# A change to a kernel

A Trainium2 kernel in raw Bass. Each change is traced through the code before it is run; then its result is given, and at the end why.

## The inputs

From the reference program:

~~~python
kernel_name = 'mk_gnn_resnorm_d2_gnn_r8_a79f28'
~~~

The reference program's inputs, by name, type and shape:

~~~text
x: float32 [12500, 64]
src: int32 [200000]
dst: int32 [200000]
edge_attr_16: float32 [200000, 16]
edge_attr_32: float32 [200000, 32]
L0_gnn_W_node: float32 [64, 64]
L0_gnn_W_edge: float32 [16, 4]
L0_gnn_attn_src: float32 [4, 16]
L0_gnn_attn_dst: float32 [4, 16]
L0_gnn_ln_gamma: float32 [64]
L0_gnn_ln_beta: float32 [64]
L1_gnn_W1: float32 [160, 128]
L1_gnn_b1: float32 [128]
L1_gnn_W2: float32 [128, 64]
L1_gnn_b2: float32 [64]
L1_gnn_Wn: float32 [64, 64]
L1_gnn_bn: float32 [64]
~~~

## The kernel

This version passes the check below. Parts that the changes do not touch are left out, as marked.

~~~python
from contextlib import ExitStack
import concourse.bass as bass
from concourse import mybir
F32 = mybir.dt.float32
BF16 = mybir.dt.bfloat16
I32 = mybir.dt.int32
ALU = mybir.AluOpType
ACT = mybir.ActivationFunctionType
AX = mybir.AxisListType
P = 128
N, E = 12500, 200000
D, H, HD = 64, 4, 16
F16, F32E = 16, 32
HID = 128
RECV = HID + D
SLOPE, EPS_SOFTMAX, EPS_LN = 0.2, 1e-8, 1e-5
LANE = 1568
NE = P * LANE
NB = 100
NP = P * NB
NC = 10
QUADS = [(0, 4), (4, 8), (8, NC)]
NPC = NC // 2
NK = NB // NC
REAL_Q = N // NB
ROW = D + 2 * H
ZCOL, MCOL = D, D + H
C0 = 32
K0 = LANE // C0
RING0 = 4
G0E = P // F16
C1 = 8
K1 = LANE // C1
RING1 = 4
BANK = 512
LOW = BANK - 1
HIGH = LANE - LOW
G1E = P // F32E
WEIGHT_DMAS_0, WEIGHT_DMAS_1 = 3, 9
XPARTS = 5
SPREAD = 5
TABS = 4
ZERO_COLS = 2048
NOWHERE = 1 << 20
def build(nc, x, xT2, src, dst, e16g, e32g, W_node2, W_nodeT2, attn2, W_edge_bd, W1e_bd, W1n, gamma, beta,
          b1, W2, b2, bn, out):
    table0 = nc.dram_tensor("table0", (NP, ROW), F32).ap()
    dst_term = nc.dram_tensor("dst_term", (NE, H), F32).ap()
    rows0 = nc.dram_tensor("rows0", (NE, ROW), F32).ap()
    table1s = nc.dram_tensor("table1s", (NP, HID), F32).ap()
    table1d = nc.dram_tensor("table1d", (NP, HID), F32).ap()
    recv_term = nc.dram_tensor("recv_term", (NE, HID), F32).ap()
    rows1 = nc.dram_tensor("rows1", (NE, HID), F32).ap()
# ... lines 54 to 59 left out
    rows1_p = rows1.rearrange("(p t) c -> p t c", t=LANE)
    recv_p = recv_term.rearrange("(p t) c -> p t c", t=LANE)
    x_q = x.rearrange("(q b) c -> q b c", b=NB)
    out_q = out.rearrange("(q b) c -> q b c", b=NB)
    with ExitStack() as ctx:
        ctx.enter_context(nc.allow_non_contiguous_dma(reason="one column of the small tables: a few elements"))
        def sb(name, shape, dt=F32):
            return ctx.enter_context(nc.sbuf_tensor(name, shape, dt))
        def sem(name):
            return ctx.enter_context(nc.semaphore(name))
        ps = ctx.enter_context(nc.psum_tensor("ps", [P, 8, 512], F32))
        src_idx = sb("src_idx", [P, LANE], I32)
        same = sb("same", [P, LANE])
# ... lines 73 to 80 left out
        same_segT = sb("same_segT", [P, P])
# ... lines 82 to 86 left out
        w1e_bd = sb("w1e_bd", [P, G1E * HID])
# ... lines 88 to 122 left out
        edge_arena = sb("edge_arena", [P, (RING0 + 2) * C0 * ROW])
        edge_terms = [sb(f"edge_terms{r}", [P, 4, P]) for r in range(4)]
        def part(arena, at, *shape):
            size = 1
            for s in shape:
                size *= s
            flat = arena[:, at:at + size]
            if len(shape) == 1:
                return flat
            if len(shape) == 2:
                return flat.rearrange("p (a b) -> p a b", b=shape[1])
            return flat.rearrange("p (a b c) -> p a b c", b=shape[1], c=shape[2])
        G0 = [part(edge_arena, s * C0 * ROW, C0, ROW) for s in range(RING0)]
        R0 = [part(edge_arena, (RING0 + r) * C0 * ROW, C0, ROW) for r in range(2)]
        W1R = C1 * HID
        G1 = [part(edge_arena, s * W1R, C1, HID) for s in range(RING1)]
        X1 = [part(edge_arena, (RING1 + s) * W1R, C1, HID) for s in range(RING1)]
        H1 = [part(edge_arena, (2 * RING1 + s) * W1R, C1, HID) for s in range(RING1)]
        score = sb("score", [P, C0, H])
        expo = sb("expo", [P, C0, 2 * H])
        wq = sb("wq", [P, C0, 2 * H])
        node_arena = sb("node_arena", [P, 13120])
        dst_i = part(node_arena, 0, LANE).bitcast(I32)
        LW = LANE + 2
# ... lines 147 to 173 left out
        var = part(node_arena, 11706, NC)
        rstd = part(node_arena, 11716, NC)
        big_a = part(node_arena, 4160, H, P)
        big_b = part(node_arena, 4672, H, P)
        big_c = part(node_arena, 5184, H, P)
        mc = part(node_arena, 5696, H)
        RG1 = [part(node_arena, r * NC * HID, NC, HID) for r in range(2)]
        rgT = [part(node_arena, 6560 + j * 4 * P, 4 * P) for j in range(len(QUADS))]
        b2_part = part(node_arena, 0, NB, D)
        fin = [part(node_arena, 2560 + r * NC * D, NC, D) for r in range(2)]
        PAIRS = NB // 2
        weights_in, weights1_in = sem("weights_in"), sem("weights1_in")
        xT_in = [sem(f"xT_in{i}") for i in range(XPARTS)]
# ... lines 187 to 219 left out
        start_ix_ready = sem("start_ix_ready")
        pss_stored, pds_stored, pds_scattered = [sem("pss_st0"), sem("pss_st1")], [sem("pds_st0"), sem("pds_st1")], [sem("pds_sc0"), sem("pds_sc1")]
        lane_recv_in = sem("lane_recv_in")
        lead_in = sem("lead_in")
        ix1_ready = sem("ix1_ready")
        gathered1 = [sem(f"gathered1_{s}") for s in range(RING1)]
        recv_in = [sem(f"recv_in{s}") for s in range(RING1)]
        e32_in = [sem(f"e32_in{s}") for s in range(RING1)]
        edge1_mm, pre_ready, relu_done = sem("edge1_mm"), sem("pre_ready"), sem("relu_done")
        dv1, rows1_ready, recv_used = sem("dv1"), sem("rows1_ready"), sem("recv_used")
        rows1_stored = [sem(f"rows1_stored{s}") for s in range(RING1)]
        carry1_mm, carry1_cp = sem("carry1_mm"), sem("carry1_cp")
        rg1_in, rg1_used, end1_ix_ready = [sem("rg1_in0"), sem("rg1_in1")], sem("rg1_used"), sem("end1_ix_ready")
        sel1_ready, rgT_mm, rgT_ready, agg_mm, agg_used = sem("sel1_ready"), sem("rgT_mm"), sem("rgT_ready"), sem("agg_mm"), sem("agg_used")
        dvf, var1_ready, std1_ready, fin_ready = sem("dvf"), sem("var1_ready"), sem("std1_ready"), sem("fin_ready")
        fin_stored = [sem("fin_stored0"), sem("fin_stored1")]
        block = ctx.enter_context(nc.Block())
        TABG = [min(3, PAIRS - 3 * g) for g in range((PAIRS + 2) // 3)]
        COLS = [(c, min(BANK, LANE + 1 - c)) for c in range(0, LANE + 1, BANK)]
        @block.sync
        def _(sp):
# ... lines 241 to 266 left out
            for c in range(2):
                sp.dma_start(edge_terms[c][:, :, :], e16g[:, 4 * c:4 * c + 4, :]).then_inc(e16_in[c], 16)
            sp.wait_ge(upto_ready, 1)
            sp.dma_start(upto[1:P, 0:1], upto[0:P - 1, NB:NB + 1]).then_inc(wraps_in, 16)
            sp.wait_ge(terms_scattered, 16 * NB)
            sp.dma_start(node_wide[:, 0:LANE * H], dst_term_p).then_inc(terms_in, 16)
            def chunk0(c, slot, it):
                par = slot % 2
                for z in range(2):
                    sp.dma_start(recv_flat[:, bass.ds(c * (2 * ZERO_COLS) + z * ZERO_COLS, ZERO_COLS)],
                                 zeros[:, :]).then_inc(recv_zeroed, 16)
                sp.wait_ge(edge_mm, c + 1)
                if not (isinstance(c, int) and c + 2 >= K0):
                    sp.dma_start(edge_terms[par][:, :, :], e16g[:, bass.ds(c * 4 + 8, 4), :]).then_inc(e16_in[par], 16)
                sp.wait_ge(rows0_ready, c + 2)
                sp.dma_start(rows0_p[:, bass.ds(c * C0, C0), :], R0[par]).then_inc(rows0_stored[par], 16)
# ... lines 283 to 292 left out
            def tables(k, r):
                sp.wait_ge(pss_out, k * NPC + (NPC + 2))
                sp.dma_start(table1s_q[:, bass.ds(k * NC, NC), :], PSs[r]).then_inc(pss_stored[r], 16)
                sp.wait_ge(pds_out, k * NPC + (NPC + 2))
                sp.dma_start(table1d_q[:, bass.ds(k * NC, NC), :], PDs[r]).then_inc(pds_stored[r], 16)
            def node_rows(k, r):
                sp.wait_ge(node0_used, k + 1)
                sp.dma_start(xc[r], x_q[:, bass.ds(k * NC + 2 * NC, NC), :]).then_inc(xh_in[r], 16)
                sp.dma_start(hc[r], table0_q[:, bass.ds(k * NC + 2 * NC, NC), :]).then_inc(xh_in[r], 16)
            node_rows(0, 0)
            with sp.Fori(0, NK // 2 - 2) as it:
                for r in range(2):
                    node_rows(it * 2 + (r + 1), 1 - r)
                    tables(it * 2 + r, r)
            node_rows(NK - 3, 1)
            for k in range(NK - 4, NK):
                tables(k, k % 2)
            for s in range(RING1):
                sp.dma_start(edge_terms[s][:, 0:2, :], e32g[:, 2 * s:2 * s + 2, :]).then_inc(e32_in[s], 16)
            for r in range(2):
                sp.wait_ge(pds_scattered[r], 16 * (NB // 2 + 1))
            for s in range(RING1 - 1):
                sp.dma_start(X1[s], recv_p[:, s * C1:s * C1 + C1, :]).then_inc(recv_in[s], 16)
            sp.wait_ge(recv_used, 1)
            sp.dma_start(X1[3], recv_p[:, 3 * C1:4 * C1, :]).then_inc(recv_in[3], 16)
            def chunk1(c, s, loads):
                if loads:
                    sp.wait_ge(edge1_mm, c + 1)
                    sp.dma_start(edge_terms[s][:, 0:2, :], e32g[:, bass.ds(c * 2 + 2 * RING1, 2), :]).then_inc(e32_in[s], 16)
                    sp.wait_ge(recv_used, c + 2)
                    sp.dma_start(X1[s], recv_p[:, bass.ds(c * C1 + RING1 * C1, C1), :]).then_inc(recv_in[s], 16)
                sp.wait_ge(rows1_ready, c + 2)
                sp.dma_start(rows1_p[:, bass.ds(c * C1, C1), :], H1[s]).then_inc(rows1_stored[s], 16)
            with sp.Fori(0, K1 // RING1 - 1) as it:
                for s in range(RING1):
                    chunk1(it * RING1 + s, s, True)
            for c in range(K1 - RING1, K1):
                chunk1(c, c % RING1, False)
            def store_out(k, r):
                sp.wait_ge(fin_ready, k + 1)
                sp.dma_start(out_q[:, bass.ds(k * NC, NC), :], fin[r][0:REAL_Q]).then_inc(fin_stored[r], 16)
            with sp.Fori(0, NK // 2) as it:
                for r in range(2):
                    store_out(it * 2 + r, r)
# ... lines 337 to 344 left out
        def _(pool):
# ... lines 346 to 369 left out
            def gather0(slot):
                for u in range(C0):
                    pool.indirect_dma_start(G0[slot][:, u, :], None, table0,
                                            bass.IndirectOffsetOnAxis(ap=ix[slot][:, u:u + 1], axis=0)).then_inc(gathered0[slot], 16)
# ... lines 374 to 378 left out
            def gather_columns(lo, hi):
                for t in range(lo, hi):
                    slot, u = divmod(t, C0)
                    if u == 0:
                        pool.wait_ge(ix0_ready, slot + 1)
                    pool.indirect_dma_start(G0[slot][:, u, :], None, table0,
                                            bass.IndirectOffsetOnAxis(ap=ix[slot][:, u:u + 1], axis=0)).then_inc(gathered0[slot], 16)
            def scatter_terms(lo, hi):
                for b in range(lo, hi):
                    pool.indirect_dma_start(dst_term, bass.IndirectOffsetOnAxis(ap=start_idx[:, b:b + 1], axis=0),
                                            a_dst[:, b, :], None, bounds_check=NE - 1, oob_is_err=False).then_inc(terms_scattered, 16)
            gather_columns(0, C0)
            pool.wait_ge(terms_zeroed, 64)
# ... lines 392 to 411 left out
            def gather_last(r, rows, RG, done):
                for b in range(NC):
                    pool.indirect_dma_start(RG[r][:, b, :], None, rows,
                                            bass.IndirectOffsetOnAxis(ap=end_ix[r][:, b:b + 1], axis=0)).then_inc(done[r], 16)
            def scatter_first(r):
                for b in range(NC):
                    pool.indirect_dma_start(recv_term, bass.IndirectOffsetOnAxis(ap=start_ix[r][:, b:b + 1], axis=0),
                                            PDs[r][:, b, :], None, bounds_check=NE - 1, oob_is_err=False).then_inc(pds_scattered[r], 16)
            for par in range(2):
                pool.wait_ge(rows0_stored[par], 16 * (1 + K0 // 2 + (1 - par)))
# ... lines 422 to 444 left out
            for k in range(NK - 4, NK):
                pool.wait_ge(pds_out, k * NPC + NPC + 2)
                pool.wait_ge(start_ix_ready, k + 1)
                scatter_first(k % 2)
            def gather1(slot):
                for u in range(C1):
                    pool.indirect_dma_start(G1[slot][:, u, :], None, table1s,
                                            bass.IndirectOffsetOnAxis(ap=ix[slot][:, u:u + 1], axis=0)).then_inc(gathered1[slot], 16)
            for r in range(2):
                pool.wait_ge(pss_stored[r], 16 * (NK // 2 + 1))
                pool.wait_ge(pds_stored[r], 16 * (NK // 2 + 1))
            pool.indirect_dma_start(X1[3][:, C1 - 1, :], None, table1d,
                                    bass.IndirectOffsetOnAxis(ap=ends_i[:, 0:1], axis=0)).then_inc(lane_recv_in, 16)
            for slot in range(RING1):
                pool.wait_ge(ix1_ready, slot + 1)
                gather1(slot)
            pool.reg_mov(gather_turn, RING1 + 1)
            pool.reg_mov(free_turn, 1)
            with pool.Fori(0, K1 // RING1 - 1) as it:
                for slot in range(RING1):
                    pool.wait_ge(nodes_ready, 1)
                    pool.wait_ge(ix1_ready, gather_turn)
                    pool.wait_ge(relu_done, free_turn)
                    pool.reg_add(gather_turn, gather_turn, 1)
                    pool.reg_add(free_turn, free_turn, 1)
                    gather1(slot)
            for s in range(RING1):
                pool.wait_ge(rows1_stored[s], 16 * (K1 // RING1 + 1))
            for r in range(2):
                pool.wait_ge(end1_ix_ready, r + 1)
                gather_last(r, rows1, RG1, rg1_in)
            pool.reg_mov(gather_turn, 3)
            with pool.Fori(0, NK // 2 - 1) as it:
                for r in range(2):
                    pool.wait_ge(nodes_ready, 1)
# ... lines 480 to 483 left out
        def _(pe):
            def mm(out_, lhsT, rhs, start=True, stop=True):
                return pe.matmul(out_, lhsT, rhs, start=start, stop=stop)
            pe.wait_ge(weights_in, 16 * WEIGHT_DMAS_0)
            mm(ps[:, 7, 0:2 * H], wnT2[:, :], acat[:, :]).then_inc(fused_mm, 1)
            pe.wait_ge(fused_in, 1)
            for g, m in enumerate(TABG):
# ... lines 491 to 511 left out
            pe.wait_ge(seg_mm, 1)
            mm(ps[:, 7, 128:256], ones[:, :], below[:, 0, :]).then_inc(fused_mm, 1)
            pe.wait_ge(seg_mm, 2)
            pe.transpose(ps[:, 7, 256:384], same_seg[:, :], ident[:, :]).then_inc(fused_mm, 1)
            def scores(c, par, it2):
                pe.wait_ge(e16_in[par], it2 * 16 + 16)
                pe.wait_ge(edge_mm_free, c + 1)
                for g in range(4):
                    last = mm(ps[:, par, 32 * g:32 * g + 32], edge_terms[par][:, g, :], we_bd[:, :])
                last.then_inc(edge_mm, 1)
# ... lines 522 to 540 left out
            def carry(k):
                pe.wait_ge(sel_ready, k + 1)
                pe.wait_ge(cc_ready, k + 1)
                for b in range(NC):
                    last = mm(ps[:, b // 5, (b % 5) * ROW:(b % 5 + 1) * ROW], carry_sel[:, b, :], carry0[:, :])
                last.then_inc(carried, 1)
            def project(k, r, next_carry):
                def turned(g):
                    pe.transpose(ps[:, 2 + (r + g) % 2, 0:P], x1c[r][:, 2 * g:2 * g + 2, :].rearrange("p a b -> p (a b)"),
                                 ident[:, :]).then_inc(x1T_mm, 1)
                pe.wait_ge(x1_ready, k + 1)
                turned(0)
                for g in range(NPC):
                    turn = (r + g) % 2
                    if g + 1 < NPC:
                        turned(g + 1)
                    pe.wait_ge(x1T_ready, k * NPC + (g + 1))
                    pe.wait_ge(pss_out, k * NPC + (g + 1))
                    for j in range(2):
                        last = mm(ps[:, 4 + turn, j * HID:(j + 1) * HID], x1T[turn], w1n[:, j, 0:HID])
                    last.then_inc(send_mm, 1)
                    pe.wait_ge(pds_out, k * NPC + (g + 1))
                    for j in range(2):
                        o = ps[:, 6 + turn, j * RECV:(j + 1) * RECV]
                        mm(o, x1T[turn], w1n[:, j, HID:HID + RECV], True, False)
                        last = mm(o, ones3[:, :], bias_parts[:, :], False, True)
                    last.then_inc(recv_mm, 1)
                    if g == 2 and next_carry:
                        carry(k + 2)
# ... lines 570 to 572 left out
            carry(1)
            with pe.Fori(0, NK // 2 - 1) as it:
                for r in range(2):
                    project(it * 2 + r, r, True)
            for k in (NK - 2, NK - 1):
                project(k, k % 2, False)
            pe.wait_ge(pss_out, NB // 2 + 2)
            pe.wait_ge(pds_out, NB // 2 + 2)
            def edge1(c, s, it):
                pe.wait_ge(e32_in[s], it * 16 + 16)
                pe.wait_ge(pre_ready, c + 1)
                for g in range(2):
                    last = mm(ps[:, 2 * s + g, :], edge_terms[s][:, g, :], w1e_bd[:, :])
                last.then_inc(edge1_mm, 1)
            with pe.Fori(0, K1 // RING1) as it:
                for s in range(RING1):
                    edge1(it * RING1 + s, s, it)
            pe.wait_ge(rows1_ready, K1 + 1)
            pe.wait_ge(pre_ready, K1 + RING1)
            mm(ps[:, 0, 0:P], H1[(K1 - 1) % RING1][:, C1 - 1, :], same_segT[:, :]).then_inc(carry1_mm, 1)
            pe.wait_ge(carry1_cp, 1)
            mm(ps[:, 1, 0:D], rgT[0][:, 0:P], w2[:, :]).then_inc(carry1_mm, 1)
            pe.wait_ge(carry1_cp, 2)
            def node1(k, r, it):
                pe.wait_ge(rg1_in[r], it * (16 * NC) + 16 * NC)
                pe.wait_ge(rgT_ready, k * len(QUADS) + len(QUADS))
# ... lines 599 to 615 left out
        def _(act):
            def ix_copy(slot, cols, width, ready):
                act.activation(ix[slot][:, 0:width], src_idx[:, cols], ACT.Copy).then_inc(ready, 1)
            for s in range(2):
                act.sem_inc(row_free[s], 1)
# ... lines 621 to 627 left out
            with act.Fori(0, NB // 2) as j:
                for i in range(2):
                    act.wait_ge(row_ready[i], j + 1)
                    act.activation(junk_a[i][:, 0:HIGH], rows[i][:, BANK:LANE + 1], ACT.Sign, bias=node_half[:, bass.ds(j * 2 + i, 1)],
                                   scale=-1.0, accum_out=sign_sum[:, bass.ds(j * 2 + i, 1)]).then_inc(row_free[i], 1)
            def turn0(c, slot, copies):
                act.wait_ge(expo_ready, c + 1)
                act.activation(wq[:, :, :], expo[:, :, :], ACT.Exp).then_inc(wq_ready, 1)
                if copies:
                    ix_copy(slot, bass.ds(c * C0 + RING0 * C0, C0), C0, ix0_ready)
# ... lines 638 to 645 left out
            act.activation(big_c, big_b, ACT.Exp).then_inc(carry_exp, 1)
            def root(turn, variance, std):
                act.wait_ge(variance, turn + 1)
                act.activation(rstd, var, ACT.Sqrt, bias=eps[:, 0:1], scale=1.0 / D).then_inc(std, 1)
            def carries_out(k):
                act.wait_ge(carried, k + 1)
                act.wait_ge(cc_free, k + 1)
                act.activation(cc.rearrange("p (a b) c -> p a (b c)", a=2), ps[:, 0:2, 0:5 * ROW], ACT.Copy).then_inc(cc_ready, 1)
            def project(k, r, pairs):
                def transposed(g):
                    turn = (r + g) % 2
                    act.wait_ge(x1T_mm, k * NPC + (g + 1 + NPC))
                    act.activation(x1T[turn], ps[:, 2 + turn, 0:P], ACT.Copy).then_inc(x1T_ready, 1)
                for g in pairs:
                    turn = (r + g) % 2
                    pair = slice(2 * g, 2 * g + 2)
                    if g == 0:
                        transposed(0)
                    if g + 1 < NPC:
                        transposed(g + 1)
                    act.wait_ge(send_mm, k * NPC + (g + 1))
                    act.activation(PSs[r][:, pair, :].rearrange("p b f -> p (b f)"), ps[:, 4 + turn, 0:2 * HID],
                                   ACT.Copy).then_inc(pss_out, 1)
                    bank = ps[:, 6 + turn, 0:2 * RECV].rearrange("p (b f) -> p b f", f=RECV)
                    act.wait_ge(recv_mm, k * NPC + (g + 1))
                    act.activation(PDs[r][:, pair, :], bank[:, :, 0:HID], ACT.Copy)
                    act.activation(node_wide[:, bass.ds(k * (NC * D) + 2 * g * D, 2 * D)].rearrange("p (b f) -> p b f", f=D),
                                   bank[:, :, HID:RECV], ACT.Copy).then_inc(pds_out, 1)
            def slots(k, r, it):
                act.wait_ge(pss_stored[r], it * 16 + 16)
                act.wait_ge(pds_stored[r], it * 16 + 16)
                act.wait_ge(pds_scattered[r], it * (16 * NC) + 16)
                act.reg_add(spare, spare, 1)
                act.activation(start_ix[r][:, :], start_idx[:, bass.ds(k * NC, NC)], ACT.Copy).then_inc(start_ix_ready, 1)
            def turn(k, r, it, last=False):
                act.wait_ge(e8_ready, k + 1)
                act.activation(f8, e8, ACT.Exp).then_inc(f8_ready, 1)
                if r is not None:
                    slots(k - 1, r, it)
                    project(k - 1, r, (0, 1, 2))
                root(k * 2, var_ready, std_ready)
                if not last:
                    carries_out(k + 1)
                if r is not None:
                    project(k - 1, r, (3, 4))
                root(k * 2 + 1, var_ready, std_ready)
            spare = act.alloc_register("spare")
            act.reg_mov(spare, 0)
            carries_out(0)
            turn(0, None, None)
            with act.Fori(0, NK // 2 - 1) as it:
                for r in range(2):
                    turn(it * 2 + (r + 1), r, it)
            turn(NK - 1, 0, NK // 2 - 1, last=True)
            slots(NK - 1, 1, NK // 2 - 1)
            project(NK - 1, 1, range(NPC))
            def turn1(c, s, it, copies):
                act.wait_ge(rows1_stored[s], it * 16 + 16)
                act.wait_ge(pre_ready, c + (1 + RING1))
                act.activation(H1[s], G1[s], ACT.Relu).then_inc(relu_done, 1)
                if copies:
                    ix_copy(s, bass.ds(c * C1 + RING1 * C1, C1), C1, ix1_ready)
            with act.Fori(0, K1 // RING1 - 1) as it:
                for s in range(RING1):
                    turn1(it * RING1 + s, s, it, True)
            for c in range(K1 - RING1, K1):
                turn1(c, c % RING1, c // RING1, False)
            def turned(k, r):
                for n, (lo, hi) in enumerate(QUADS):
                    act.wait_ge(rgT_mm, k * len(QUADS) + (n + 1))
                    act.activation(rgT[n][:, 0:(hi - lo) * P], ps[:, 4 + n, 0:(hi - lo) * P], ACT.Copy).then_inc(rgT_ready, 1)
                act.activation(end_ix[r][:, :], end_idx[:, bass.ds(k * NC + 2 * NC, NC)], ACT.Copy).then_inc(end1_ix_ready, 1)
            act.wait_ge(carry1_cp, 2)
            turned(0, 0)
            with act.Fori(0, NK // 2 - 1) as it:
                for r in range(2):
                    turned(it * 2 + (r + 1), 1 - r)
# ... lines 723 to 727 left out
        def _(dve):
            done = [0]
            def link(ins):
                done[0] += 1
                ins.then_inc(dv, 1)
                dve.wait_ge(dv, done[0])
            tt, ts, stt, scan = dve.tensor_tensor, dve.tensor_scalar, dve.scalar_tensor_tensor, dve.tensor_tensor_scan
            for s in range(2):
                dve.sem_inc(row_free[s], 1)
            dve.sem_inc(edge_mm_free, 2)
            dve.sem_inc(pds_out, 2)
            dve.sem_inc(cc_free, 1)
            dve.sem_inc(pre_ready, RING1)
            dve.sem_inc(agg_used, 2)
            dve.sem_inc(x1T_mm, NPC)
            dve.sem_inc(rgT_ready, len(QUADS))
            dve.memset(end_idx[:, NB:NB + 2 * NC], 0)
            dve.memset(R0[1][:, C0 - 1, :], 0.0).then_inc(rows0_ready, 1)
            dve.wait_ge(fused_mm, 1)
# ... lines 747 to 773 left out
            def not_before(k):
                return ts(below[:, :, :], iota_q[:, :, :], lows[:, k], None, ALU.is_ge)
            def lanes_hot(k, r):
                stt(onehot[r], iota_q[:, :, :], nexts[:, k], below[:, :, :], ALU.is_lt, ALU.mult).then_inc(onehot_ready, 1)
            link(not_before(slice(0, 1)))
            lanes_hot(slice(0, 1), 0)
            rows = [ps[:, 4 * i, :] for i in range(2)]
            STEPSC = 6
# ... lines 782 to 784 left out
                    def step(ins):
                        n[0] += 1
                        ins.then_inc(dvc, 1)
                        dve.wait_ge(dvc, it * (2 * STEPSC) + (r * STEPSC + n[0]))
# ... lines 789 to 832 left out
            link(tt(same[:, 0:1], ends[:, 0:1], ends[:, 2:3], ALU.is_equal))
            ts(below[:, 0, :], ident[:, :], ends[:, 3:4], None, ALU.mult).then_inc(seg_mm, 1)
            dve.wait_ge(fused_mm, 2)
            stt(same_seg[:, :], ps[:, 7, 128:256], ends[:, 0:1], earlier[:, :], ALU.is_equal, ALU.mult).then_inc(seg_mm, 1)
            dve.wait_ge(fused_mm, 3)
            dve.tensor_copy(same_segT[:, :], ps[:, 7, 256:384]).then_inc(seg_mm, 1)
            dve.wait_ge(weights1_in, 16 * WEIGHT_DMAS_1)
            for j in range(2):
# ... lines 841 to 851 left out
            link(tt(bias_rest[:, :], bias_rest[:, :], mid, ALU.subtract))
            stt(bias_parts[:, :], bias_rest[:, :], mine[2], bias_sum[:, :], ALU.mult, ALU.add).then_inc(own_term, 1)
            terms = node_wide[:, 0:LANE * H].rearrange("p (t h) -> p t h", h=H)
            dve.wait_ge(terms_in, 16)
# ... lines 856 to 860 left out
            def wide(ap, shape):
                return ap.to_broadcast(shape)
            def turn0(c, slot, it):
# ... lines 864 to 866 left out
                M = R[:, :, MCOL:ROW]
# ... lines 868 to 872 left out
                dve.wait_ge(edge_mm_free, c + 3)
                stt(score[:, :, :], score[:, :, :], SLOPE, score[:, :, :], ALU.mult, ALU.max).then_inc(dv0, 1)
                dve.wait_ge(dv0, c * 4 + 2)
                dve.wait_ge(rows0_stored[par], it * 32 + (16 * (slot // 2) + 16))
# ... lines 877 to 885 left out
                feats = G[:, :, 0:D].rearrange("p t (h d) -> p t h d", d=HD)
                tt(feats, feats, wide(wq[:, :, 0:H].unsqueeze(3), [P, C0, H, HD]), ALU.mult).then_inc(dv0, 1)
                dve.wait_ge(dv0, c * 4 + 4)
                dve.wait_ge(rows0_ready, c + 1)
# ... lines 890 to 906 left out
            link(dve.tensor_reduce(mc, big_a, AX.X, ALU.max))
            tt(big_b, big_a, wide(mc.unsqueeze(2), [P, H, P]), ALU.subtract).then_inc(carry_exp, 1)
            dve.wait_ge(carry_exp, 2)
            tt(big_c, big_c, seg4, ALU.mult).then_inc(carry_ready, 1)
# ... lines 911 to 915 left out
            def choose(k, ready):
                ts(carry_sel[:, :, :], iota_q[:, :, :], firsts[:, bass.ds(k, 1)], None, ALU.is_equal).then_inc(ready, 1)
            def norm(chain, turn, variance, std):
                chain(dve.tensor_reduce(mu, ya, AX.X, ALU.add))
                chain(ts(mu, mu, 1.0 / D, None, ALU.mult))
                chain(tt(ya, ya, wide(mu.unsqueeze(2), [P, NC, D]), ALU.subtract))
                chain(tt(sq, ya, ya, ALU.mult))
                dve.tensor_reduce(var, sq, AX.X, ALU.add).then_inc(variance, 1)
                dve.wait_ge(std, turn + 1)
                chain(dve.reciprocal(rstd, rstd))
            def chained(sem_, start, steps):
                n = [0]
                def chain(ins):
                    n[0] += 1
                    ins.then_inc(sem_, 1)
                    dve.wait_ge(sem_, start + n[0])
                def end():
                    assert n[0] == steps, n[0]
                return chain, end
            STEPS0 = 24
            def node0(k, r, it, first=False, more=True):
                chain, end = chained(dvn, k * STEPS0, STEPS0)
                RG, x1 = RG0[r], x1c[r]
# ... lines 939 to 960 left out
                dve.sem_inc(cc_free, 1)
                ts(end_ix[r][:, :], end_idx[:, bass.ds(k * NC + 2 * NC, NC)], 1.0, None, ALU.mult).then_inc(end_ix_ready, 1)
                chain(tt(ya, ya, sq, ALU.add))
                chain(tt(ya, ya, hc[r][:, :, 0:D], ALU.add))
# ... lines 965 to 971 left out
                if not first:
                    dve.wait_ge(x1T_mm, k * NPC)
                tt(x1, ya, wide(rstd.unsqueeze(2), [P, NC, D]), ALU.mult).then_inc(x1_ready, 1)
                end()
            choose(0, sel_ready)
            node0(0, 0, 0, first=True)
            with dve.Fori(0, NK // 2 - 1) as it:
                for r in range(2):
                    node0(it * 2 + (r + 1), 1 - r, it + r)
            node0(NK - 1, 1, NK // 2 - 1, more=False)
            dve.wait_ge(pds_out, NB // 2 + 2)
            for r in range(2):
                dve.wait_ge(pss_stored[r], 16 * (NK // 2 + 1))
            own = node_wide[:, :].rearrange("p (b d) -> p b d", d=D)
            link(tt(b2_part, wide(has[:, :].unsqueeze(2), [P, NB, D]), wide(row_bc[:, 2:3, :], [P, NB, D]), ALU.mult))
            link(tt(own, own, b2_part, ALU.add))
            link(dve.memset(H1[RING1 - 1][:, C1 - 1, :], 0.0))
            dve.sem_inc(rows1_ready, 1)
            dve.wait_ge(lane_recv_in, 16)
            HOLDS, STEPS1 = C1, 2 * C1 - 1
            def turn1(c, s, it, start, first=False, final=False):
                X, Xb = X1[s], X1[(s - 1) % RING1]
                Hc, Hb = H1[(s - 1) % RING1], H1[(s - 2) % RING1]
                if not final:
                    dve.wait_ge(recv_in[s], it * 16 + 16)
                if not first:
                    dve.wait_ge(relu_done, c)
                    dve.wait_ge(rows1_ready, c)
                n = 0
                for u in range(C1):
                    if not final:
                        if u:
                            dve.wait_ge(dv1, start + (n - (0 if first else 1)))
                        stt(X[:, u, :], X[:, u - 1, :] if u else Xb[:, C1 - 1, :], same[:, bass.ds(c * C1 + u, 1)],
                            X[:, u, :], ALU.mult, ALU.add).then_inc(dv1, 1)
                        n += 1
                    if not first:
                        if u:
                            dve.wait_ge(dv1, start + (n - (0 if final else 1)))
                        a = stt(Hc[:, u, :], Hc[:, u - 1, :] if u else Hb[:, C1 - 1, :], same[:, bass.ds(c * C1 - C1 + u, 1)],
                                Hc[:, u, :], ALU.mult, ALU.add)
                        if u < C1 - 1:
                            a.then_inc(dv1, 1)
                            n += 1
                        else:
                            a.then_inc(rows1_ready, 1)
                if final:
                    return
                assert n == (HOLDS if first else STEPS1)
                dve.wait_ge(dv1, start + n)
                dve.wait_ge(gathered1[s], it * (16 * C1) + 16 * C1)
                tt(G1[s], G1[s], X, ALU.add).then_inc(recv_used, 1)
                dve.wait_ge(recv_used, c + 1)
                dve.wait_ge(edge1_mm, c + 1)
                for g in range(2):
                    part_g = G1[s][:, G1E * g:G1E * g + G1E, :].rearrange("p t f -> p (t f)")
                    last = tt(part_g, part_g, ps[:, 2 * s + g, :], ALU.add)
                last.then_inc(pre_ready, 1)
            turn1(0, 0, 0, 0, first=True)
            with dve.Fori(0, K1 // RING1 - 1) as it:
                for i in range(RING1):
                    c = it * RING1 + (i + 1)
                    turn1(c, (i + 1) % RING1, it + (i + 1) // RING1, it * (RING1 * STEPS1) + (HOLDS + i * STEPS1))
            for c in range(K1 - RING1 + 1, K1):
                turn1(c, c % RING1, c // RING1, HOLDS + (c - 1) * STEPS1)
            turn1(K1, K1 % RING1, K1 // RING1, HOLDS + (K1 - 1) * STEPS1, final=True)
            dve.wait_ge(rg0_in[0], 16 * NB // 2)
            dve.wait_ge(rg0_in[1], 16 * NB // 2)
            dve.tensor_copy(end_ix[0][:, :], end_idx[:, 0:NC])
            link(dve.tensor_copy(end_ix[1][:, :], end_idx[:, NC:2 * NC]))
            dve.sem_inc(end1_ix_ready, 2)
            dve.wait_ge(carry1_mm, 1)
            dve.tensor_copy(rgT[0][:, 0:P], ps[:, 0, 0:P]).then_inc(carry1_cp, 1)
            dve.wait_ge(carry1_mm, 2)
            dve.tensor_copy(carry1[:, :], ps[:, 1, 0:D]).then_inc(carry1_cp, 1)
            STEPS2 = 7
            def node1(k, r, it, more=True):
                chain, end = chained(dvf, k * STEPS2, STEPS2)
                five = lambda a: a.rearrange("p (a b) d -> p a b d", b=5)
                dve.wait_ge(agg_mm, k + 1)
                if more:
                    choose(k + 1, sel1_ready)
                chain(tt(five(ya), ps[:, 2 * r:2 * r + 2, 0:5 * D].rearrange("p a (b d) -> p a b d", d=D),
                         wide(inv_deg[:, bass.ds(k * NC, NC)].rearrange("p (a b) -> p a b", b=5).unsqueeze(3), [P, 2, 5, D]), ALU.mult))
                dve.sem_inc(agg_used, 1)
                chain(tt(ya, ya, node_wide[:, bass.ds(k * (NC * D), NC * D)].rearrange("p (b d) -> p b d", d=D), ALU.add))
                norm(chain, k, var1_ready, std1_ready)
                dve.wait_ge(fin_stored[r], it * 16 + 16)
                tt(fin[r], ya, wide(rstd.unsqueeze(2), [P, NC, D]), ALU.mult).then_inc(fin_ready, 1)
                dve.wait_ge(fin_ready, k + 1)
                end()
# ... lines 1063 to 1068 left out
def kernel(**inputs):
# ... lines 1070 to 1075 left out
    def grouped(v, per):
        f = v.shape[1]
        v = lanes(v, 0).reshape(P, LANE // per, per, f)
        return np.ascontiguousarray(v.transpose(2, 3, 1, 0).reshape(per * f, LANE // per, P))
    def placed(shape, blocks):
        m = np.zeros(shape, blocks[0][2].dtype)
        for row, col, v in blocks:
            m[row:row + v.shape[0], col:col + v.shape[1]] = v
        return m
    W1 = a["L1_gnn_W1"]
    arrays = {
# ... lines 1087 to 1093 left out
        "W_nodeT2_d": np.ascontiguousarray(np.tile(a["L0_gnn_W_node"].T, (1, 2))),
# ... lines 1095 to 1104 left out
    args = [nc.dram_tensor(n, v.shape, mybir.dt.from_np(v.dtype), kind="ExternalInput").ap() for n, v in arrays.items()]
    args.append(nc.dram_tensor("out_d", (N, D), F32, kind="ExternalOutput").ap())
# ... lines 1107 to 1109 left out
~~~

## The check

Each version is built for the chip and then run in the instruction-level simulator with its race detector on. The run must end, and the outputs must be finite and agree with the reference within bounds. A version can fail by a data race, a semaphore race, a deadlock, NaN or inf, wrong values, a read of memory that it has not written, or a refusal by the build. The simulator fills memory that was never written with NaN and refuses most reads of bytes that still belong to an earlier tile.

## Change 1, to the kernel above

~~~diff
--- before.py
+++ after.py
@@ -29,7 +29,7 @@
 K0 = LANE // C0
 RING0 = 4
 G0E = P // F16
-C1 = 8
+C1 = 16
 K1 = LANE // C1
 RING1 = 4
 BANK = 512
@@ -136,8 +136,7 @@
         R0 = [part(edge_arena, (RING0 + r) * C0 * ROW, C0, ROW) for r in range(2)]
         W1R = C1 * HID
         G1 = [part(edge_arena, s * W1R, C1, HID) for s in range(RING1)]
-        X1 = [part(edge_arena, (RING1 + s) * W1R, C1, HID) for s in range(RING1)]
-        H1 = [part(edge_arena, (2 * RING1 + s) * W1R, C1, HID) for s in range(RING1)]
+        H1 = [part(edge_arena, (RING1 + r) * W1R, C1, HID) for r in range(2)]
         score = sb("score", [P, C0, H])
         expo = sb("expo", [P, C0, 2 * H])
         wq = sb("wq", [P, C0, 2 * H])
@@ -177,6 +176,12 @@
         big_b = part(node_arena, 4672, H, P)
         big_c = part(node_arena, 5184, H, P)
         mc = part(node_arena, 5696, H)
+        T1 = C1 + 1
+        F1 = [part(node_arena, i * HID * T1, HID * T1) for i in range(5)]
+        F1_f = [f.rearrange("p (f t) -> p f t", t=T1) for f in F1]
+        hold1, XF1, HF1 = (0, 1), 2, (3, 4)
+        X1 = part(node_arena, 5 * HID * T1, C1, HID)
+        lead = part(node_arena, 5 * HID * T1 + W1R, HID)
         RG1 = [part(node_arena, r * NC * HID, NC, HID) for r in range(2)]
         rgT = [part(node_arena, 6560 + j * 4 * P, 4 * P) for j in range(len(QUADS))]
         b2_part = part(node_arena, 0, NB, D)
@@ -223,11 +228,12 @@
         lead_in = sem("lead_in")
         ix1_ready = sem("ix1_ready")
         gathered1 = [sem(f"gathered1_{s}") for s in range(RING1)]
-        recv_in = [sem(f"recv_in{s}") for s in range(RING1)]
+        recv_in, xf_ready, xf_free = sem("recv_in"), sem("xf_ready"), sem("xf_free")
+        hold1_ready, scanned1, psum1_free, arena_free = sem("hold1_ready"), sem("scanned1"), sem("psum1_free"), sem("arena_free")
         e32_in = [sem(f"e32_in{s}") for s in range(RING1)]
         edge1_mm, pre_ready, relu_done = sem("edge1_mm"), sem("pre_ready"), sem("relu_done")
-        dv1, rows1_ready, recv_used = sem("dv1"), sem("rows1_ready"), sem("recv_used")
-        rows1_stored = [sem(f"rows1_stored{s}") for s in range(RING1)]
+        dv1, rows1_ready = sem("dv1"), sem("rows1_ready")
+        rows1_stored = [sem(f"rows1_stored{r}") for r in range(2)]
         carry1_mm, carry1_cp = sem("carry1_mm"), sem("carry1_cp")
         rg1_in, rg1_used, end1_ix_ready = [sem("rg1_in0"), sem("rg1_in1")], sem("rg1_used"), sem("end1_ix_ready")
         sel1_ready, rgT_mm, rgT_ready, agg_mm, agg_used = sem("sel1_ready"), sem("rgT_mm"), sem("rgT_ready"), sem("agg_mm"), sem("agg_used")
@@ -308,26 +314,26 @@
             for k in range(NK - 4, NK):
                 tables(k, k % 2)
             for s in range(RING1):
-                sp.dma_start(edge_terms[s][:, 0:2, :], e32g[:, 2 * s:2 * s + 2, :]).then_inc(e32_in[s], 16)
+                sp.dma_start(edge_terms[s][:, :, :], e32g[:, 4 * s:4 * s + 4, :]).then_inc(e32_in[s], 16)
             for r in range(2):
                 sp.wait_ge(pds_scattered[r], 16 * (NB // 2 + 1))
-            for s in range(RING1 - 1):
-                sp.dma_start(X1[s], recv_p[:, s * C1:s * C1 + C1, :]).then_inc(recv_in[s], 16)
-            sp.wait_ge(recv_used, 1)
-            sp.dma_start(X1[3], recv_p[:, 3 * C1:4 * C1, :]).then_inc(recv_in[3], 16)
-            def chunk1(c, s, loads):
+            sp.wait_ge(arena_free, 1)
+            sp.dma_start(X1, recv_p[:, 0:C1, :]).then_inc(recv_in, 16)
+            def chunk1(c, s, loads, follows=True):
+                r = s % 2
+                if follows:
+                    sp.wait_ge(xf_ready, c + 1)
+                    sp.dma_start(X1, recv_p[:, bass.ds(c * C1 + C1, C1), :]).then_inc(recv_in, 16)
                 if loads:
                     sp.wait_ge(edge1_mm, c + 1)
-                    sp.dma_start(edge_terms[s][:, 0:2, :], e32g[:, bass.ds(c * 2 + 2 * RING1, 2), :]).then_inc(e32_in[s], 16)
-                    sp.wait_ge(recv_used, c + 2)
-                    sp.dma_start(X1[s], recv_p[:, bass.ds(c * C1 + RING1 * C1, C1), :]).then_inc(recv_in[s], 16)
+                    sp.dma_start(edge_terms[s][:, :, :], e32g[:, bass.ds(c * 4 + 4 * RING1, 4), :]).then_inc(e32_in[s], 16)
                 sp.wait_ge(rows1_ready, c + 2)
-                sp.dma_start(rows1_p[:, bass.ds(c * C1, C1), :], H1[s]).then_inc(rows1_stored[s], 16)
+                sp.dma_start(rows1_p[:, bass.ds(c * C1, C1), :], H1[r]).then_inc(rows1_stored[r], 16)
             with sp.Fori(0, K1 // RING1 - 1) as it:
                 for s in range(RING1):
                     chunk1(it * RING1 + s, s, True)
-            for c in range(K1 - RING1, K1):
-                chunk1(c, c % RING1, False)
+            for c in range(K1 // RING1 * RING1 - RING1, K1):
+                chunk1(c, c % RING1, c + RING1 < K1, c + 1 < K1)
             def store_out(k, r):
                 sp.wait_ge(fin_ready, k + 1)
                 sp.dma_start(out_q[:, bass.ds(k * NC, NC), :], fin[r][0:REAL_Q]).then_inc(fin_stored[r], 16)
@@ -453,7 +459,8 @@
             for r in range(2):
                 pool.wait_ge(pss_stored[r], 16 * (NK // 2 + 1))
                 pool.wait_ge(pds_stored[r], 16 * (NK // 2 + 1))
-            pool.indirect_dma_start(X1[3][:, C1 - 1, :], None, table1d,
+            pool.wait_ge(arena_free, 1)
+            pool.indirect_dma_start(lead, None, table1d,
                                     bass.IndirectOffsetOnAxis(ap=ends_i[:, 0:1], axis=0)).then_inc(lane_recv_in, 16)
             for slot in range(RING1):
                 pool.wait_ge(ix1_ready, slot + 1)
@@ -468,8 +475,12 @@
                     pool.reg_add(gather_turn, gather_turn, 1)
                     pool.reg_add(free_turn, free_turn, 1)
                     gather1(slot)
-            for s in range(RING1):
-                pool.wait_ge(rows1_stored[s], 16 * (K1 // RING1 + 1))
+            for c in range(K1 // RING1 * RING1, K1):
+                pool.wait_ge(ix1_ready, c + 1)
+                pool.wait_ge(relu_done, c - RING1 + 1)
+                gather1(c % RING1)
+            for r in range(2):
+                pool.wait_ge(rows1_stored[r], 16 * (K1 // 2 + 1))
             for r in range(2):
                 pool.wait_ge(end1_ix_ready, r + 1)
                 gather_last(r, rows1, RG1, rg1_in)
@@ -580,16 +591,18 @@
             pe.wait_ge(pds_out, NB // 2 + 2)
             def edge1(c, s, it):
                 pe.wait_ge(e32_in[s], it * 16 + 16)
-                pe.wait_ge(pre_ready, c + 1)
-                for g in range(2):
-                    last = mm(ps[:, 2 * s + g, :], edge_terms[s][:, g, :], w1e_bd[:, :])
+                pe.wait_ge(psum1_free, c + 1)
+                for g in range(4):
+                    last = mm(ps[:, 4 * (s % 2) + g, :], edge_terms[s][:, g, :], w1e_bd[:, :])
                 last.then_inc(edge1_mm, 1)
             with pe.Fori(0, K1 // RING1) as it:
                 for s in range(RING1):
                     edge1(it * RING1 + s, s, it)
+            for c in range(K1 // RING1 * RING1, K1):
+                edge1(c, c % RING1, c // RING1)
             pe.wait_ge(rows1_ready, K1 + 1)
-            pe.wait_ge(pre_ready, K1 + RING1)
-            mm(ps[:, 0, 0:P], H1[(K1 - 1) % RING1][:, C1 - 1, :], same_segT[:, :]).then_inc(carry1_mm, 1)
+            pe.wait_ge(psum1_free, K1 + 2)
+            mm(ps[:, 0, 0:P], H1[(K1 - 1) % 2][:, C1 - 1, :], same_segT[:, :]).then_inc(carry1_mm, 1)
             pe.wait_ge(carry1_cp, 1)
             mm(ps[:, 1, 0:D], rgT[0][:, 0:P], w2[:, :]).then_inc(carry1_mm, 1)
             pe.wait_ge(carry1_cp, 2)
@@ -699,17 +712,36 @@
             turn(NK - 1, 0, NK // 2 - 1, last=True)
             slots(NK - 1, 1, NK // 2 - 1)
             project(NK - 1, 1, range(NPC))
-            def turn1(c, s, it, copies):
-                act.wait_ge(rows1_stored[s], it * 16 + 16)
-                act.wait_ge(pre_ready, c + (1 + RING1))
-                act.activation(H1[s], G1[s], ACT.Relu).then_inc(relu_done, 1)
+            def hold_1(c, r):
+                act.activation(F1_f[hold1[r]][:, :, 1:T1], same[:, bass.ds(c * C1, C1)].unsqueeze(1).to_broadcast([P, HID, C1]),
+                               ACT.Copy).then_inc(hold1_ready, 1)
+            def recv_1(c):
+                act.wait_ge(recv_in, c * 16 + 16)
+                act.wait_ge(xf_free, c + 1)
+                act.activation(F1_f[XF1][:, :, 1:T1].rearrange("p f t -> p t f"), X1, ACT.Copy).then_inc(xf_ready, 1)
+            def turn1(c, s, copies, follows=True, holds=True):
+                r = s % 2
+                act.wait_ge(pre_ready, c + 1)
+                act.wait_ge(rows1_ready, c + 1)
+                act.activation(F1_f[HF1[r]][:, :, 1:T1].rearrange("p f t -> p t f"), G1[s], ACT.Relu).then_inc(relu_done, 1)
                 if copies:
                     ix_copy(s, bass.ds(c * C1 + RING1 * C1, C1), C1, ix1_ready)
+                if follows:
+                    recv_1(c + 1)
+                act.wait_ge(scanned1, c + 2)
+                act.wait_ge(rows1_stored[r], (c - r) * 8 + 16)
+                act.activation(H1[r], F1_f[HF1[r]][:, :, 1:T1].rearrange("p f t -> p t f"), ACT.Copy).then_inc(rows1_ready, 1)
+                if holds:
+                    hold_1(c + 2, r)
+            act.wait_ge(arena_free, 1)
+            for r in range(2):
+                hold_1(r, r)
+            recv_1(0)
             with act.Fori(0, K1 // RING1 - 1) as it:
                 for s in range(RING1):
-                    turn1(it * RING1 + s, s, it, True)
-            for c in range(K1 - RING1, K1):
-                turn1(c, c % RING1, c // RING1, False)
+                    turn1(it * RING1 + s, s, True)
+            for c in range(K1 // RING1 * RING1 - RING1, K1):
+                turn1(c, c % RING1, c + RING1 < K1, c + 1 < K1, c + 2 < K1)
             def turned(k, r):
                 for n, (lo, hi) in enumerate(QUADS):
                     act.wait_ge(rgT_mm, k * len(QUADS) + (n + 1))
@@ -737,7 +769,7 @@
             dve.sem_inc(edge_mm_free, 2)
             dve.sem_inc(pds_out, 2)
             dve.sem_inc(cc_free, 1)
-            dve.sem_inc(pre_ready, RING1)
+            dve.sem_inc(psum1_free, 2)
             dve.sem_inc(agg_used, 2)
             dve.sem_inc(x1T_mm, NPC)
             dve.sem_inc(rgT_ready, len(QUADS))
@@ -985,62 +1017,64 @@
             own = node_wide[:, :].rearrange("p (b d) -> p b d", d=D)
             link(tt(b2_part, wide(has[:, :].unsqueeze(2), [P, NB, D]), wide(row_bc[:, 2:3, :], [P, NB, D]), ALU.mult))
             link(tt(own, own, b2_part, ALU.add))
-            link(dve.memset(H1[RING1 - 1][:, C1 - 1, :], 0.0))
+            dve.memset(F1_f[hold1[0]][:, :, 0:1], 0.0)
+            link(dve.memset(F1_f[hold1[1]][:, :, 0:1], 0.0))
             dve.sem_inc(rows1_ready, 1)
+            dve.sem_inc(scanned1, 1)
+            dve.sem_inc(arena_free, 1)
             dve.wait_ge(lane_recv_in, 16)
-            HOLDS, STEPS1 = C1, 2 * C1 - 1
-            def turn1(c, s, it, start, first=False, final=False):
-                X, Xb = X1[s], X1[(s - 1) % RING1]
-                Hc, Hb = H1[(s - 1) % RING1], H1[(s - 2) % RING1]
-                if not final:
-                    dve.wait_ge(recv_in[s], it * 16 + 16)
+            dve.tensor_copy(F1_f[XF1][:, :, 0:1], lead.unsqueeze(2)).then_inc(xf_free, 1)
+            STEPS_1 = 4
+            by_edge = lambda i: F1_f[i][:, :, 1:T1].rearrange("p f t -> p t f")
+            def sums1(c, r, turn):
+                dve.wait_ge(dv1, turn * STEPS_1 + 1)
+                dve.wait_ge(relu_done, c + 1)
+                scan(F1[HF1[r]], F1[hold1[r]], F1[HF1[r]], 0.0, ALU.mult, ALU.add).then_inc(scanned1, 1)
+            def lead1(c, r):
+                dve.wait_ge(scanned1, c + 1)
+                dve.wait_ge(rows1_ready, c + 1)
+                dve.tensor_copy(F1_f[HF1[r]][:, :, 0:1], F1_f[HF1[1 - r]][:, :, C1:T1]).then_inc(dv1, 1)
+            def turn1(c, s, it, first=False):
+                r = s % 2
+                if first:
+                    dve.sem_inc(dv1, 1)
+                else:
+                    lead1(c - 1, 1 - r)
+                dve.wait_ge(gathered1[s], it * (16 * C1) + 16 * C1)
+                dve.wait_ge(edge1_mm, c + 1)
+                pre = G1[s].rearrange("p t f -> p (t f)")
+                tt(pre, pre, ps[:, 4 * r:4 * r + 4, :].rearrange("p a b -> p (a b)"), ALU.add).then_inc(psum1_free, 1)
                 if not first:
-                    dve.wait_ge(relu_done, c)
-                    dve.wait_ge(rows1_ready, c)
-                n = 0
-                for u in range(C1):
-                    if not final:
-                        if u:
-                            dve.wait_ge(dv1, start + (n - (0 if first else 1)))
-                        stt(X[:, u, :], X[:, u - 1, :] if u else Xb[:, C1 - 1, :], same[:, bass.ds(c * C1 + u, 1)],
-                            X[:, u, :], ALU.mult, ALU.add).then_inc(dv1, 1)
-                        n += 1
-                    if not first:
-                        if u:
-                            dve.wait_ge(dv1, start + (n - (0 if final else 1)))
-                        a = stt(Hc[:, u, :], Hc[:, u - 1, :] if u else Hb[:, C1 - 1, :], same[:, bass.ds(c * C1 - C1 + u, 1)],
-                                Hc[:, u, :], ALU.mult, ALU.add)
-                        if u < C1 - 1:
-                            a.then_inc(dv1, 1)
-                            n += 1
-                        else:
-                            a.then_inc(rows1_ready, 1)
-                if final:
-                    return
-                assert n == (HOLDS if first else STEPS1)
-                dve.wait_ge(dv1, start + n)
-                dve.wait_ge(gathered1[s], it * (16 * C1) + 16 * C1)
-                tt(G1[s], G1[s], X, ALU.add).then_inc(recv_used, 1)
-                dve.wait_ge(recv_used, c + 1)
-                dve.wait_ge(edge1_mm, c + 1)
-                for g in range(2):
-                    part_g = G1[s][:, G1E * g:G1E * g + G1E, :].rearrange("p t f -> p (t f)")
-                    last = tt(part_g, part_g, ps[:, 2 * s + g, :], ALU.add)
-                last.then_inc(pre_ready, 1)
-            turn1(0, 0, 0, 0, first=True)
-            with dve.Fori(0, K1 // RING1 - 1) as it:
+                    sums1(c - 1, 1 - r, c)
+                dve.wait_ge(xf_ready, c + 1)
+                dve.wait_ge(hold1_ready, c + 1)
+                dve.wait_ge(xf_free, c + 1)
+                scan(F1[XF1], F1[hold1[r]], F1[XF1], 0.0, ALU.mult, ALU.add).then_inc(dv1, 1)
+                if first:
+                    dve.memset(F1_f[HF1[1]][:, :, C1:T1], 0.0)
+                dve.wait_ge(dv1, c * STEPS_1 + 2)
+                dve.wait_ge(psum1_free, c + 3)
+                tt(G1[s], G1[s], by_edge(XF1), ALU.add).then_inc(pre_ready, 1)
+                dve.tensor_copy(F1_f[XF1][:, :, 0:1], F1_f[XF1][:, :, C1:T1]).then_inc(dv1, 1)
+                dve.wait_ge(pre_ready, c + 1)
+                dve.wait_ge(dv1, c * STEPS_1 + 3)
+                dve.sem_inc(xf_free, 1)
+                dve.sem_inc(dv1, 1)
+            turn1(0, 0, 0, first=True)
+            with dve.Fori(0, K1 // RING1) as it:
                 for i in range(RING1):
-                    c = it * RING1 + (i + 1)
-                    turn1(c, (i + 1) % RING1, it + (i + 1) // RING1, it * (RING1 * STEPS1) + (HOLDS + i * STEPS1))
-            for c in range(K1 - RING1 + 1, K1):
-                turn1(c, c % RING1, c // RING1, HOLDS + (c - 1) * STEPS1)
-            turn1(K1, K1 % RING1, K1 // RING1, HOLDS + (K1 - 1) * STEPS1, final=True)
+                    turn1(it * RING1 + (i + 1), (i + 1) % RING1, it + (i + 1) // RING1)
+            turn1(K1 - 1, (K1 - 1) % RING1, (K1 - 1) // RING1)
+            lead1(K1 - 1, (K1 - 1) % 2)
+            sums1(K1 - 1, (K1 - 1) % 2, K1)
             dve.wait_ge(rg0_in[0], 16 * NB // 2)
             dve.wait_ge(rg0_in[1], 16 * NB // 2)
             dve.tensor_copy(end_ix[0][:, :], end_idx[:, 0:NC])
             link(dve.tensor_copy(end_ix[1][:, :], end_idx[:, NC:2 * NC]))
             dve.sem_inc(end1_ix_ready, 2)
             dve.wait_ge(carry1_mm, 1)
+            for r in range(2):
+                dve.wait_ge(rows1_stored[r], 16 * (K1 // 2 + 1))
             dve.tensor_copy(rgT[0][:, 0:P], ps[:, 0, 0:P]).then_inc(carry1_cp, 1)
             dve.wait_ge(carry1_mm, 2)
             dve.tensor_copy(carry1[:, :], ps[:, 1, 0:D]).then_inc(carry1_cp, 1)
~~~

### Trace

1. Inventory, in diff order.
- C1 is 16, so K1 = 98.
- `H1` becomes two slots of `edge_arena`.
- `node_arena` gains `F1[0..4]`, `X1` and `lead`.
- `recv_in` becomes one semaphore. `xf_ready`, `xf_free`, `hold1_ready`, `scanned1`, `psum1_free` and `arena_free` are new. `recv_used` goes, and `rows1_stored` shrinks to 2.
- SP loads four edge groups per chunk and one `X1`.
- Pool gathers into `lead`, gains tail gathers 96 and 97, and waits on two stores.
- PE fills four banks per chunk, with a tail.
- ACT gains `hold_1`, `recv_1` and a transposing ReLU and copy.
- DVE replaces per-column `stt` by two scans per chunk.

2. Space. W1R = 2048. G1 covers 0..8192 and H1 covers 8192..12288, inside 6*32*72 = 13824. T1 = 17 and HID*T1 = 2176, so F1 ends at 10880, X1 at 12928 and lead at 13056, inside 13120. No `sb` allocation grows. Semaphores: +6 new, -3 `recv_in`, -1 `recv_used`, -2 `rows1_stored`, net 0.

3. Trip counts, K1//RING1 = 24.
- SP: loop 0..91, tail 92..97. The last edge load is c=93, columns 388..392 of 1568/4 = 392. The last X1 load is at c=96, columns 1552..1568.
- Pool: slots 0..3, loop 4..95 (23*4), tail 96 and 97 with `relu_done` at 93 and 94, which continues `free_turn`.
- ACT: index copies at c=0..93 serve 4..97.
- PE: 0..95, then 96 and 97 with it=24; `e32_in[0]` then needs 400, which is 25 loads.
- DVE: turn 0, loop 1..96, then 97 with `gathered1[1]` at 25*256.
All counts meet.

4. PSUM. `psum1_free` starts at 2 and `tt` of chunk c raises it to c+3. `edge1(c)` waits c+1: chunk 2 needs 3, hence the read of chunk 0, and both use banks 0..3. Chunk 97 needs 98, the read of chunk 95, banks 4..7. Each matmul writes 512 fp32, one bank. DVE reads four banks in one instruction with G1 as its other input; the Trainium skill's page "Advanced Engine Details and Errata" says one instruction may read multiple banks. The final bank 0 matmul waits for 100 = 98+2, so every read has landed.

5. Scan meaning. Each feature owns 17 cells. `hold1` cell 0 is 0, so the state restarts as 0*state + lead cell; cells 1..16 take `same`. That equals the old X[u-1]*same + X[u]. Is a cell read unwritten? XF1 cell 0 comes from `lead`, after `lane_recv_in`; cells 1..16 come from `recv_1`. HF1[0] cell 0 comes from HF1[1] cell 16, zeroed in turn 0. Hold cells 1..16 come from `hold_1` under `hold1_ready`. None is.

6. `dv1`. Turn 0: `sem_inc` gives 1, scan 2, copy 3, `sem_inc` 4. Turn c: `lead1` 4c+1, scan 4c+2, copy 4c+3, increment 4c+4. Could an increment of another kind satisfy a wait early? `sums1` at turn c waits 4c+1 with 4c already counted, so only the `lead1` copy can supply it. `dv1` 4c+2 likewise needs the scan. The last `sums1` uses turn=98 and waits 393, supplied by the final `lead1`.

7. XF1 reuse. ACT may write cells 1..16 for c+1 only at `xf_free` c+2, issued after waits on `pre_ready` c+1 (the add has read XF1) and `dv1` 4c+3 (the lead copy has read cell 16). The add reads cells 1..16 while the copy writes cell 0, so they are disjoint. The next scan waits for `xf_ready` and `xf_free`. X1 is reloaded after `xf_ready` c+1, so only one load shares `recv_in`; each wait of 16(c+1) is a full count.

8. HF1 reuse. Can ReLU(c) overwrite HF1[r] before its cell 16 from chunk c-2 is copied? In turn c, `lead1(c-1)` reads it, and `sums1` waits `dv1` 4c+1 before the add that raises `pre_ready` to c+1, for which ReLU(c) waits. Ordered. `lead1(c)` writes cell 0 while ReLU(c) may write cells 1..16: different bytes. The H1 copy waits `scanned1` c+2, where the initial 1 plus scans 0..c make c+2.

9. Hold and H1 reuse. `hold_1(c+2, r)` follows the `scanned1` c+2 wait, and the XF1 scan of chunk c precedes that scan on DVE's FIFO. H1[r] for c=2 waits 8*2+16 = 32; c=3 gives (3-1)*8+16 = 32; c=97 gives 784. With the starting 16 that the old `it * 16 + 16` wait also needed, these match stores 0, 1 and 95. The line giving that 16 is left out; how it enumerates the semaphores cannot be judged.

10. Cycle test, middle chunk c. ACT blocks on `scanned1` c+2 after ReLU(c) and `recv_1(c+1)`. DVE's turn c+1 needs `rows1_ready` c+1 (ACT turn c-1), gather c+1 (`relu_done` c-2) and `edge1_mm` c+2 (`psum1_free` c+2), all earlier work. `recv_1(c+1)` needs SP's load at the head of chunk c, reached after `rows1_ready` c+1, again ACT turn c-1. Nothing waits on its own future. The start is also open: DVE raises `arena_free` before waiting for `lane_recv_in`, and Pool needs only `arena_free` and the stores.

11. Arena takeover. `hold_1` writes 0..4352, inside `b2_part` (0..6400), whose last reader is linked before `arena_free`. XF1 and HF1 writes follow `lane_recv_in`, for which Pool waited on both `pss_stored` and `pds_stored`. The X1 load waits for `pds_scattered` and `arena_free` but not for the last `pds_stored`. Would it meet PDs at 10880..12928? `var` and `rstd` sit at 11706..11726, inside that range; a pair of PDs needs 2560 words and only 1394 remain above. Their address is in omitted lines, as is whether other parts live past 8096 or a name `lead` existed before. No printed conflict.

12. Exit. RG1 (0..2560) overlaps hold1; Pool waits `rows1_stored` 16*50 = 800 on both, implying scan 97 and copy 97 are complete. rgT[0] at 6560 lies in HF1[0]; DVE waits `carry1_mm` and both stores. The PE carry reads H1[1], chunk 97, after `rows1_ready` 99 = 1+98. `fin` and `ya` are written later still.

13. Operands. The transposed views have three dims with partition first; the ACT broadcast is a step-0 source read. Dtypes are fp32. ACT reads `same` after `arena_free`, well after its writers.

14. Weighing. No printed line yields a fault. The riskiest new access is ReLU(c) into HF1[r] against the lead copy of its cell 16, closed by `dve.wait_ge(dv1, turn * STEPS_1 + 1)` ahead of `pre_ready`. The remaining doubt is the omitted arena layout and the initial increments. The forecast is a pass.

Verdict before the run: it passes the check (chance of passing: 77 in 100).

### Result

The version passed the check. It also gave the right result on a Trainium2 chip.

## Why change 1 passed

A near version failed with a data race:

~~~text
RaceCondition: Single-core race (core 0)
WRITE(node_arena) without proper synchronization with prior op READ(node_arena) which is Activation instruction #456, but this WRITE is only synchronized with Activation instructions through #453. The current op is SDMA packets on HWDGE queue of SP (qSPDynamicHW) engines 0,1,2,3,4,5,6,7,8,9,10,11,12,13,14,15 (#295 on engine 0).
Prior Instruction I-4182 : ACT Activation wait:S[xf_free]>=1 out=[dt.float32@node_arena_set+4353:[[13120, 128], [1, 16], [17, 128]]] in=[dt.float32@node_arena_set+10880:[[13120, 128], [1, 2048]], 0, 1, 0] func=ActivationFunctionType.Copy  update:S[xf_ready]++1
[cut]
~~~

From that version to this one:

~~~diff
--- before.py
+++ after.py
@@ -229,5 +229,5 @@
         ix1_ready = sem("ix1_ready")
         gathered1 = [sem(f"gathered1_{s}") for s in range(RING1)]
-        recv_in, x1_used, xf_ready, xf_free = sem("recv_in"), sem("x1_used"), sem("xf_ready"), sem("xf_free")
+        recv_in, xf_ready, xf_free = sem("recv_in"), sem("xf_ready"), sem("xf_free")
         hold1_ready, scanned1, psum1_free, arena_free = sem("hold1_ready"), sem("scanned1"), sem("psum1_free"), sem("arena_free")
         e32_in = [sem(f"e32_in{s}") for s in range(RING1)]
@@ -323,5 +323,5 @@
                 r = s % 2
                 if follows:
-                    sp.wait_ge(x1_used, c + 1)
+                    sp.wait_ge(xf_ready, c + 1)
                     sp.dma_start(X1, recv_p[:, bass.ds(c * C1 + C1, C1), :]).then_inc(recv_in, 16)
                 if loads:
@@ -720,5 +720,4 @@
                 act.wait_ge(xf_free, c + 1)
                 act.activation(F1_f[XF1][:, :, 1:T1].rearrange("p f t -> p t f"), X1, ACT.Copy).then_inc(xf_ready, 1)
-                act.sem_inc(x1_used, 1)
             def turn1(c, s, copies, follows=True, holds=True):
                 r = s % 2
~~~

The change keeps a single `X1`. ACT's `recv_1` reads it to turn a chunk into `XF1`, and SP then reloads it with the next chunk, so the reload needs proof that this read has finished.

The line that gives it is `sp.wait_ge(xf_ready, c + 1)`. `xf_ready` rises by `.then_inc(xf_ready, 1)` on the activation that reads `X1`. No initial increment of it is printed, so c + 1 means that reads 0 to c are complete. The load for c + 1 comes only after them.

The near version waited on `x1_used`, raised by a separate `act.sem_inc(x1_used, 1)` behind the activation. The message names that activation, I-4182: input at 10880, which is 5 * 2176, the start of `X1`; output at 4353, which is cell 1 of `XF1`; wait `xf_free` >= 1, so it is `recv_1(0)`. The conflicting write is an SP HWDGE DMA, likely the load of chunk 1 into `X1`. It was synchronized only through Activation #453, while the read is #456.

The rule is in the Trainium skill's PSUM page: an update on the engine instruction fires on completion, whereas the sequencer waits only for earlier instructions to be dispatched. The message agrees for `sem_inc`.

The trace in hindsight. The forecast was right. Step 7 decided the risk that the near version shows: "X1 is reloaded after `xf_ready` c+1". It did not say that the increment sits on the reading activation itself, which is the whole difference, and step 14 ranked another access, `HF1`, as riskiest. Recounting the trip counts, the `dv1` values up to 393, the store counts 32, 784 and 800, and the arena ends 12928 and 13056 gives the same figures. Steps 9 and 11 left doubts on omitted lines: the initial 16 on `rows1_stored`, and the place of the PDs, other parts and an earlier `lead`. The pass shows no fault from them in this run; the addresses stay unprinted.

To carry over. When a change reduces a DMA-filled buffer to one slot, check that the semaphore releasing it is not incremented by a separate `sem_inc` issued behind the engine instruction that last reads it with no wait covering that instruction and no explicit drain between; an increment on that instruction itself serves.
